# Low-rank adapted layer with polynomial terms and two SwiGLU blocks

A Trainium2 kernel in raw Bass, and a series of changes to it. Each change is traced through the code, then its result is given.

SP streams weight pieces into four slots of `raw`, while the pool queue gathers the LoRA rows by slot id and loads `su_raw`. ACT writes a rounded F32R copy of each operand, DVE subtracts it to get the low part, and PE forms most products from three matmuls. Most SwiGLU chunks use seven products `p1` to `p7` over the banks `BANK_A`, `BANK_B`, `BANK_C` and `BANK_E`, with partial sums copied by ACT and added by DVE in between. For the second SwiGLU, PE computes low-rank weight updates in banks 6, 7 and 0, and DVE adds them to the raw pieces before they are split. Counting semaphores order all of this across the queues.

## The inputs

The reference program's inputs, by name, type and shape:

~~~text
x: float32 [8, 128, 512]
itok_B_0_7: int32 [8]
itok_B_0_23: int32 [8]
L0_cond_W: float32 [512, 512]
L0_cond_Wr: float32 [8, 512]
L0_cond_A: float32 [8, 16, 512]
L0_cond_B: float32 [8, 512, 16]
L0_attn_up_w: float32 [128, 512]
L0_attn_gate_w: float32 [128, 512]
L0_attn_local_point: float32 [128]
L0_attn_local_approx_output: float32 [512, 128]
L0_attn_fuse_weight: float32 [512, 128, 6]
L0_attn_discount_factor: float32 [6]
L0_attn_ffn_gate_w: float32 [1248, 512]
L0_attn_ffn_up_w: float32 [1248, 512]
L0_attn_ffn_down_w: float32 [512, 1248]
L0_cond2_W: float32 [512, 512]
L0_cond2_b: float32 [512]
L0_cond2_lora_As: float32 [32, 512, 16]
L0_cond2_lora_Bs: float32 [32, 16, 512]
L0_ffn_w1: float32 [1376, 512]
L0_ffn_w3: float32 [1376, 512]
L0_ffn_w2: float32 [512, 1376]
L0_ffn_lora_A1: float32 [16, 512]
L0_ffn_lora_B1: float32 [1376, 16]
L0_ffn_lora_A3: float32 [16, 512]
L0_ffn_lora_B3: float32 [1376, 16]
L0_ffn_lora_A2: float32 [16, 1376]
L0_ffn_lora_B2: float32 [512, 16]
~~~

## The kernel

This version passes the check below. Parts that the changes do not touch are left out, as marked.

~~~python
from contextlib import ExitStack
import concourse.bass as bass
from concourse import mybir
ALU = mybir.AluOpType
ACT = mybir.ActivationFunctionType
AX = mybir.AxisListType
F32 = mybir.dt.float32
F32R = mybir.dt.float32r
I32 = mybir.dt.int32
BF16 = mybir.dt.bfloat16
P = 128
BATCH, SEQ, D = 8, 128, 512
TOKENS = BATCH * SEQ
HALVES = 2
N = TOKENS // HALVES
TILES = N // P
KC = D // P
EXPERTS, RANK = 8, 16
SLOTS = 32
ORDERS = 6
THD = 2.5
F1, F2 = 1248, 1376
C1, C2 = -(-F1 // P), -(-F2 // P)
SCALING = 2.0
LANG_BIAS = 5.0
BIG = 3.0e38
P_CW = 0
P_CA = P_CW + KC
P_CB = P_CA + 1
P_UP = P_CB + 1
P_GATE = P_UP + 1
P_AP = P_GATE + 1
P_FFN = P_AP + 1 + ORDERS
PHASES = (((0, 5), (5, 5)), ((0, 6), (6, 5)))
CLASSIC = (0, 2)
RING = 4
WARM = 39
KS = 96
LO_A = slice(64, 96)
LO_B = slice(32, 64)
SU_LOADS = 6
S2_B = 3 * D
KB = TILES * RANK
TOP, BOTTOM = slice(0, KB), slice(KB, 2 * KB)
S_WR = 0
S_LP = S_WR + KC * EXPERTS
S_B2 = S_LP + 1
S_DISC = S_B2 + KC
S_REV = S_DISC + ORDERS
S_IOTA = S_REV + EXPERTS
S_MASK = S_IOTA + EXPERTS
S_ID = S_MASK + TILES
S_COLS = S_ID + P
FIRST = ([("x", 0, 0), ("w", 0, 0)] + [("x", 0, c) for c in range(1, KC)]
         + [("w", 0, 1), ("x", 1, 0), ("x", 1, 1), ("w", 0, 2), ("x", 1, 2), ("x", 1, 3), ("w", 0, 3)])
OUTPUTS = ([(0, c, slice(0, N), KC + c) for c in range(KC)] + [(1, c, slice(0, N), c) for c in range(KC - 1)]
           + [(1, KC - 1, slice(0, N // 2), KC - 1), (1, KC - 1, slice(N // 2, N), KC)])
SLOT = [p % RING for p in range(P_FFN)]
P_CHUNK, P_HALF, P_FULL = ([], []), [], []
for _s in range(2):
    for _ph, (_c0, _n) in enumerate(PHASES[_s]):
        for _i in range(_n):
            P_CHUNK[_s].append(len(SLOT))
            SLOT += [0, 1] if _i % 2 == 0 else [3, 2]
        if _ph == 0:
            P_HALF.append(len(SLOT))
            SLOT += [2, 3, 0, 1, 2] if _s == 0 else [0, 1, 2, 3, 2, 3]
        else:
            P_FULL.append(len(SLOT))
            SLOT += [2, 3, 0, 1, 2]
    if _s == 0:
        P_S13 = len(SLOT)
        P_S2 = P_S13 + 1
        P_W2 = P_S2 + 4
        SLOT += [3, 0, 1, 2, 3, 0, 1, 2, 3]
PIECES = len(SLOT)
PLANE = 7 * 256
# ... lines 78 to 81 left out
RAWS = {"A11": (0, 2816), "A21": (256, 2560), "A12": (512, 2304), "A22": (768, 2048)}
SUMS = {"S1": 1024, "S2": 1280, "S3": 1536, "S4": 1792}
OPERAND = {"A11": (0, 1536), "A12": (256, 1280), "A22": (512, 1024),
# ... lines 85 to 87 left out
BANK_A, BANK_B, BANK_C, BANK_E = (2, 4), (3, 5), 1, 0
PASS = ((0, 2, 3, 1), (0, 4, 5, 1))
def x_count(h, c):
    return KC * h + c + 1
def place(s, c):
    for ph, (c0, n) in enumerate(PHASES[s]):
        if c0 <= c < c0 + n:
            return ph, c - c0, n
def build(nc, x, ids_b, slot_ids, small, pieces, lora_a, lora_b, stk_up, out):
    with ExitStack() as ctx:
        def sb(name, shape, dt=F32):
            return ctx.enter_context(nc.sbuf_tensor(name, shape, dt))
        def sem(name):
            return ctx.enter_context(nc.semaphore(name))
        AT = 16512
        SLOT_BYTES = 2 * N * 4
        HT_AT, G_AT = AT, AT + 14 * SLOT_BYTES
        sb("arena", [P, (26 * SLOT_BYTES + 64) // 4])
        HT = nc.alloc_sbuf_tensor_at("HT", [P, 7, 2, 2, N], F32R, offset=HT_AT)
        G = nc.alloc_sbuf_tensor_at("G", [P, 12, 2, N], F32R, offset=G_AT)
        HF = nc.alloc_sbuf_tensor_at("HF", [P, HALVES, KC, N], F32, offset=HT_AT + T2 * 2 * SLOT_BYTES)
        HF2 = [nc.alloc_sbuf_tensor_at(f"HF2{g}", [P, 2, N], F32, offset=G_AT + g * SLOT_BYTES) for g in (5, 7, 9, 11)]
        X = sb("X", [P, HALVES, KC, N])
        WU = sb("WU", [P, 2, 2, PLANE], F32R)
        DW = sb("DW", [P, 2, 2, N], F32R)
        raw = sb("raw", [P, 6, N])
        T = sb("T", [P, 8, N])
        ga_raw = sb("ga_raw", [P, BATCH * KC * RANK])
        sm = sb("sm", [P, S_COLS])
        idb = sb("idb", [P, BATCH], I32)
        idf = sb("idf", [P, BATCH])
        slot_i = sb("slot_i", [1, BATCH], I32)
        slot_f = sb("slot_f", [1, 3, BATCH])
        slot_ok = sb("slot_ok", [1, BATCH], I32)
        WR = sb("WR", [P, KC, 2, EXPERTS], F32R)
        warm = sb("warm", [P, P], BF16)
        unused = sb("unused", [P, 1])
        coef = sb("coef", [P, ORDERS])
        lang = sb("lang", [P, BATCH, EXPERTS])
        S13 = sb("S13", [KS, D], F32R)
        S2 = sb("S2", [KS, 4 * D], F32R)
        SU = sb("SU", [KS, 4 * P], F32R)
        su_raw = sb("su_raw", [KS, 4 * P])
        lg = sb("lg", [P, BATCH, EXPERTS])
        lg2 = sb("lg2", [P, BATCH, EXPERTS])
        eq = sb("eq", [P, 2, BATCH, EXPERTS])
        one1 = sb("one1", [P, BATCH, EXPERTS])
        one2 = sb("one2", [P, BATCH, EXPERTS])
        col = sb("col", [P, 8, BATCH])
        PS = ctx.enter_context(nc.psum_tensor("PS", [P, 8, N], F32))
        PB = [PS[:, i, :] for i in range(8)]
        raw_flat = raw[:].rearrange("p a n -> p (a n)")
        wu_flat = WU[:].rearrange("p a b n -> p (a b n)")
        def wu_at(k):
            return wu_flat[:, k:k + 2 * N].rearrange("p (b n) -> p b n", b=2)
        XS = [[HT[:, T2 + k // 2, k % 2] for k in range(KC)], [G[:, KC + k] for k in range(KC)]]
        CW = [G[:, k] for k in range(KC)]
        CA, CB, UPW, GATEW = G[:, 8], G[:, 9], DW[:, 0], DW[:, 1]
        GATED = [G[:, 10], G[:, 11]]
        APW = [wu_at(2 * N * m) for m in range(ORDERS + 1)]
        TERM = [[G[:, 2 * m + h] if m < ORDERS else DW[:, h] for m in range(ORDERS + 1)] for h in range(HALVES)]
        H = [[HT[:, (B11, B21)[c // 2], c % 2] for c in range(KC)], [HT[:, (B12, B22)[c // 2], c % 2] for c in range(KC)]]
# ... lines 150 to 153 left out
        MASKED = [wu_at(0), wu_at(2 * N)]
        gb_raw = T[:, 6:8, :]
        LT = T[0:2 * EXPERTS, 6:8, :]
        HFQ = [{B11: HF[:, 0, 0:2], B21: HF[:, 0, 2:4], B12: HF[:, 1, 0:2], B22: HF[:, 1, 2:4]},
               {B11: HF2[0][:], B21: HF2[1][:], B12: HF2[2][:], B22: HF2[3][:]}]
        LOGITS, LOWB, GATEST = (0, 2), (1, 6), (2, 0)
        LOGITST = LOGITS[0]
        BASE1 = ((3, 7, 4, 5), (0, 1, 2, 3))
        UPB, GATEB = (4, 6), (5, 7)
        APB = ((0, 1, 2, 3), (4, 5, 6, 7))
        CLASSB = (((0, 1), (2, 3)), ((4, 5), (0, 1)))
        DOWNB = ((4, 5, 6, 7), (0, 1, 2, 3))
        LOW2B = (4, 1)
        BASE2 = ((5, 6, 7, 0), (2, 3, 4, 5))
        x_in = [[sem(f"x_in{h}{c}") for c in range(KC)] for h in range(HALVES)]
        small_in = sem("small_in")
        ids_in = sem("ids_in")
        slots_in = sem("slots_in")
        raw_in = [sem(f"raw_in{s}") for s in range(RING)]
        lora_a_in, lora_b_in = sem("lora_a_in"), sem("lora_b_in")
# ... lines 174 to 241 left out
        def f32(ap):
            return ap.bitcast(F32)
        def raw_slot(p):
            k = (0, 1, 4, 5)[SLOT[p]]
            return raw[:, k, :]
        def raw_count(p):
            return 16 * SLOT[:p + 1].count(SLOT[p])
        def before_in_slot(p):
            return max(q for q in range(p) if SLOT[q] == SLOT[p])
        def term_count(h, m):
            return 2 * (m - 1) + h + 1
        def split_count(h, m):
            return 2 * h + m + 1 if m < 2 else 2 * m + h + 1
        def a2_part(h, part):
            return A2S[:, h, :].rearrange("p (k a b r) -> p k a b r", k=KC, a=2, b=TILES)[:, :, part]
        def a2_raw(h):
            return (ga_raw[:, h * KC * KB:(h + 1) * KC * KB]
                    .rearrange("p (b k r) -> p k b r", k=KC, b=TILES))
        def fast(s, c):
            return c if s == 0 else C1 + c - CLASSIC[1]
        def unit(s, c):
            return C1 * s + c
        def merge_of(c):
            return c if c < 6 else 12 + (c - 6)
        MERGE_HALF, MERGE_FULL = 6, 17
        def par(s, c):
            return place(s, c)[1] % 2
        def wu_set(s, c):
            return (par(s, c) + s) % 2
        def wu_prior(s, c):
            ph, i, _ = place(s, c)
            return c - 2 if i >= 2 or place(s, c - 1)[1] % 2 == 1 else (c - 1 if i == 0 else c - 3)
        def g_pair(s, c, part):
            i = place(s, c)[1]
            return G[:, 2 * i:2 * i + 2, part, :]
        def g_of(s, c, h):
            return G[:, 2 * place(s, c)[1] + h]
        def full_w(s, j):
            return DW[:, j] if j < 2 else wu_at(2 * PLANE * (1 - s) + 2 * N * (j - 2))
        block = ctx.enter_context(nc.Block())
        @block.sync
        def _(sp):
            for kind, h, c in FIRST:
                if kind == "x":
                    sp.dma_start(X[:, h, c, :], x[h, c]).then_inc(x_in[h][c], 16)
                else:
                    sp.dma_start(raw_slot(P_CW + c), pieces[P_CW + c]).then_inc(raw_in[SLOT[P_CW + c]], 16)
            for p in range(RING, PIECES):
                sp.wait_ge(w_ready, before_in_slot(p) + 1)
                sp.dma_start(raw_slot(p), pieces[p]).then_inc(raw_in[SLOT[p]], 16)
            for n, (h, c, cols, _) in enumerate(OUTPUTS):
                sp.wait_ge(out_ready, n + 1)
                sp.dma_start(out[h, c, :, cols], X[:, h, c, cols]).then_inc(out_done, 16)
            sp.wait_ge(out_done, 16 * len(OUTPUTS))
        @block.gpsimd
        def _(pool):
            pool.dma_start(sm[:], small).then_inc(small_in, 16)
            pool.dma_start(idb[:], ids_b).then_inc(ids_in, 16)
            pool.dma_start(slot_i[:], slot_ids).then_inc(slots_in, 16)
            pool.dma_start(su_raw[:], stk_up[0]).then_inc(su_in, 16)
            pool.wait_ge(slots_ok, 1)
            for b in range(BATCH):
                s = pool.value_load(slot_ok[0:1, b:b + 1], min_val=0, max_val=SLOTS - 1)
                pool.dma_start(ga_raw[:, b * KC * RANK:(b + 1) * KC * RANK], lora_a[s]).then_inc(lora_a_in, 16)
            pool.wait_ge(t_ready, 4)
            for b in range(BATCH):
                s = pool.value_load(slot_ok[0:1, b:b + 1], min_val=0, max_val=SLOTS - 1)
                for row in (b % TILES * RANK, KB + b % TILES * RANK):
                    pool.dma_start(gb_raw[row:row + RANK, b // TILES, :], lora_b[s]).then_inc(lora_b_in, 16)
            for q in range(1, SU_LOADS):
                pool.wait_ge(su_ready, q)
                pool.dma_start(su_raw[:], stk_up[q]).then_inc(su_in, 16)
        @block.scalar
        def _(act):
            def copy(o, i):
                return nc.scalar.activation(o, i, ACT.Copy)
            def x_hi(h, c):
                act.wait_ge(x_in[h][c], 16)
                copy(XS[h][c][:, 0, :], X[:, h, c, :]).then_inc(hi_x, 1)
            def w_hi(p, dst):
                act.wait_ge(raw_in[SLOT[p]], raw_count(p))
                copy(dst[:, 0, :], raw_slot(p)).then_inc(hi_w, 1)
            def gate_low(h):
                act.wait_ge(low_mul, h + 1)
                copy(GATED[h][:, 0, :], T[:, 2 + h, :]).then_inc(hi_low, 1)
            def base_hi(h, c):
# ... lines 328 to 331 left out
                hi.then_inc(hi_base, 1)
            act.wait_ge(warm_ready, 1)
            nc.scalar.activation(unused[:], warm[:, 0:1], ACT.Exp)
            for kind, h, c in FIRST:
# ... lines 336 to 339 left out
                else:
# ... lines 341 to 343 left out
                    act.wait_ge(small_in, 16)
                    copy(WR[:, :, 0, :], sm[:, S_WR:S_WR + KC * EXPERTS].rearrange("p (k e) -> p k e", k=KC)).then_inc(hi_wr, 1)
            w_hi(P_CA, CA)
            w_hi(P_CB, CB)
# ... lines 348 to 363 left out
            for m in range(ORDERS + 1):
                p = P_AP + m
                act.wait_ge(raw_in[SLOT[p]], raw_count(p))
                scale = coef[:, m - 1:m] if m else 1.0
                nc.scalar.activation(APW[m][:, 0, :], raw_slot(p), ACT.Copy, scale=scale).then_inc(hi_w, 1)
# ... lines 369 to 384 left out
            for m in range(2, ORDERS + 1):
                for h in range(HALVES):
                    term_hi(h, m)
            def t_hi(op, src, made, count):
                act.wait_ge(t_made, made)
                copy(HT[:, op, :, 0, :], src).then_inc(hi_t, 1)
            def part1_hi(s, c, free, n):
                act.wait_ge(free, n)
                p = P_CHUNK[s][c]
                if s == 0:
                    act.wait_ge(raw_in[SLOT[p]], raw_count(p))
                else:
                    act.wait_ge(merged, merge_of(c) + 1)
                k = par(s, c)
                copy(WU[:, wu_set(s, c), 0, PART1[k]], raw_flat[:, RAW1[k]]).then_inc(hi_w, 1)
            def part2_hi(s, c, free, n):
                act.wait_ge(free, n)
                act.wait_ge(sums_done, fast(s, c) + 1)
                k = par(s, c)
                copy(WU[:, wu_set(s, c), 0, PART2[k]], raw_flat[:, RAW2[k]]).then_inc(hi_w, 1)
            def half_hi(s, q):
                if q >= 2:
                    act.wait_ge(half_read, (0, 5)[s] + q - 1)
                p = P_HALF[s] + q
                if s == 0:
                    act.wait_ge(raw_in[SLOT[p]], raw_count(p))
                else:
                    act.wait_ge(merged, MERGE_HALF + q + 1)
                copy(DW[:, q % 2, 0, :], raw_slot(p)).then_inc(hi_w, 1)
            def full_hi(s, j):
                if j == 0:
                    act.wait_ge(half_read, (5, 11)[s])
                if j == 2:
                    act.wait_ge(p4_done, fast(s, (8, 9)[s]) + 1)
                p = P_FULL[s] + j
                if s == 0:
                    act.wait_ge(raw_in[SLOT[p]], raw_count(p))
                else:
                    act.wait_ge(merged, MERGE_FULL + j + 1)
                copy(full_w(s, j)[:, 0, :], raw_slot(p)).then_inc(hi_w, 1)
            def copy_ab(s, c, free, n):
                k = par(s, c)
                act.wait_ge(free, n)
                act.wait_ge(p1_done, fast(s, c) + 1)
                copy(PB[BANK_B[k]], PB[BANK_A[k]]).then_inc(copied_ab, 1)
            def copy_bc(s, c, free, n):
                act.wait_ge(free, n)
                act.wait_ge(p6_done, fast(s, c) + 1)
                copy(PB[BANK_C], PB[BANK_B[par(s, c)]]).then_inc(copied_bc, 1)
            def copy_e(s, c):
                if fast(s, c):
                    act.wait_ge(added_d, fast(s, c))
                act.wait_ge(p5_done, fast(s, c) + 1)
                copy(T[:, 4, :], PB[BANK_E]).then_inc(copied_e, 1)
            def silu_of(s, c, h, done, n, bank):
                act.wait_ge(done, n)
                if unit(s, c):
                    act.wait_ge(g_mul[h], unit(s, c))
                nc.scalar.activation(T[:, h, :], PB[bank], ACT.Silu).then_inc(silu[h], 1)
            def fast_silu(s, c, h):
                k = par(s, c)
                silu_of(s, c, h, (p2_done, p3_done)[h], fast(s, c) + 1, (BANK_A, BANK_B)[h][k])
            def g_hi(s, c):
                for h in range(HALVES):
                    act.wait_ge(g_mul[h], unit(s, c) + 1)
                copy(g_pair(s, c, 0), T[:, 2:4, :]).then_inc(hi_g, 1)
            def steady(s, c):
                part1_hi(s, c + 1, p4_done, fast(s, wu_prior(s, c + 1)) + 1)
                copy_bc(s, c, g_mul[0], unit(s, c))
                g_hi(s, c - 1)
                copy_e(s, c)
                part2_hi(s, c + 1, p4_done, fast(s, wu_prior(s, c + 1)) + 1)
                fast_silu(s, c, 0)
                copy_ab(s, c + 1, silu[1], unit(s, c - 1) + 1)
                fast_silu(s, c, 1)
            def su_hi(q):
                act.wait_ge(su_in, 16 * (q + 1))
                if q:
                    act.wait_ge(merge_done, merge_of(2 * q - 1) + 1)
                copy(SU[:], su_raw[:]).then_inc(hi_su, 1)
            act.wait_ge(upgate_done, 4)
            t_hi(T1, HFQ[0][B11], 1, 1)
# ... lines 467 to 478 left out
            fast_silu(0, 0, 0)
            copy_ab(0, 1, res_added, 6)
            fast_silu(0, 0, 1)
            for c in range(1, 4):
                steady(0, c)
            copy_bc(0, 4, g_mul[0], 4)
            half_hi(0, 0)
            g_hi(0, 3)
            copy_e(0, 4)
            fast_silu(0, 4, 0)
            half_hi(0, 1)
            fast_silu(0, 4, 1)
            g_hi(0, 4)
            half_hi(0, 2)
            half_hi(0, 3)
            half_hi(0, 4)
# ... lines 495 to 501 left out
            fast_silu(0, 5, 0)
            copy_ab(0, 6, pass_added, 7)
            fast_silu(0, 5, 1)
            for c in range(6, 9):
                steady(0, c)
            copy_bc(0, 9, g_mul[0], 9)
            full_hi(0, 0)
            g_hi(0, 8)
            copy_e(0, 9)
            full_hi(0, 1)
            fast_silu(0, 9, 0)
            full_hi(0, 2)
            fast_silu(0, 9, 1)
            g_hi(0, 9)
            full_hi(0, 3)
            full_hi(0, 4)
            act.wait_ge(raw_in[SLOT[P_S13]], raw_count(P_S13))
            copy(S13[:], raw_slot(P_S13)[0:KS]).then_inc(hi_w, 1)
            for k in range(4):
                act.wait_ge(raw_in[SLOT[P_S2 + k]], raw_count(P_S2 + k))
                copy(S2[:, k * D:(k + 1) * D], raw_slot(P_S2 + k)[0:KS]).then_inc(hi_w, 1)
            def x1_hi(h):
                act.wait_ge(down1_done, KC * (h + 1))
                for c in range(KC):
                    act.wait_ge(x1_done, KC * h + c + 1)
                    copy(XS2[h][c][:, 0, :], X[:, h, c, :]).then_inc(hi_x1, 1)
# ... lines 528 to 538 left out
            def low_hi(h):
                act.wait_ge(low_mul, HALVES + h + 1)
                copy(MASKED[h][:, 0, :], T[:, h, :]).then_inc(hi_low, 1)
                copy(MASKED[h][BOTTOM, 1, :], T[TOP, h, :]).then_inc(stacked_low, 1)
# ... lines 543 to 548 left out
            def classic_hi(c, k):
                at = 0 if par(1, c) == 0 else 2048
                k = k if par(1, c) == 0 else 1 - k
                copy(WU[:, wu_set(1, c), 0, k * N:(k + 1) * N], raw_flat[:, at + k * N:at + (k + 1) * N]).then_inc(hi_w, 1)
            def classic_silu(c, h):
                silu_of(1, c, h, classic_done, 4 * c + 2 * h + 1, CLASSB[c][h][0])
# ... lines 555 to 631 left out
        def _(dve):
            steps = [0]
            def step(ins):
                steps[0] += 1
                ins.then_inc(dve_step, 1)
                dve.wait_ge(dve_step, steps[0])
            V = nc.vector
            def lo(dst, full, hi):
                return V.tensor_tensor(dst, full, f32(hi), ALU.subtract)
            def x_lo(h, c):
                dve.wait_ge(hi_x, KC * h + c + 1)
                lo(XS[h][c][:, 1, :], X[:, h, c, :], XS[h][c][:, 0, :]).then_inc(x_ready, 1)
            def w_lo(p, dst):
                dve.wait_ge(hi_w, p + 1)
                lo(dst[:, 1, :], raw_slot(p), dst[:, 0, :]).then_inc(w_ready, 1)
            def small_col(a, n=1):
                return sm[:, a:a + n]
            full = [P, BATCH, EXPERTS]
            def over_e(ap):
                return ap.unsqueeze(2).to_broadcast(full)
# ... lines 652 to 686 left out
            def base_lo(h, c):
                dve.wait_ge(hi_base, KC * h + c + 1)
                lo(H[h][c][:, 1, :], PB[BASE1[h][c]][:], H[h][c][:, 0, :]).then_inc(base_ready, 1)
# ... lines 690 to 740 left out
            def term_lo(h, m):
                dve.wait_ge(hi_term, split_count(h, m))
                src = T[:, 4 + 2 * h + m % 2, :] if m else PB[UPB[h]][:]
                lo(TERM[h][m][:, 1, :], src, TERM[h][m][:, 0, :]).then_inc(term_ready, 1)
# ... lines 745 to 764 left out
            def t_add(dst, a, b):
                V.tensor_tensor(dst, a, b, ALU.subtract).then_inc(t_made, 1)
            def t_lo(op, src, n):
                dve.wait_ge(hi_t, n)
                lo(HT[:, op, :, 1, :], src, HT[:, op, :, 0, :]).then_inc(t_ready, 1)
            def raws(s, c, name):
                a = RAWS[name][par(s, c)]
                return raw_flat[:, a:a + 256]
            def sum_at(name):
                return raw_flat[:, SUMS[name]:SUMS[name] + 256]
# ... lines 775 to 792 left out
            def part1_lo(s, c):
                dve.wait_ge(hi_w, P_CHUNK[s][c] + 1)
                k, w = par(s, c), WU[:, wu_set(s, c)]
                lo(w[:, 1, PART1[k]], raw_flat[:, RAW1[k]], w[:, 0, PART1[k]]).then_inc(w_ready, 1)
            def part2_lo(s, c):
                dve.wait_ge(hi_w, P_CHUNK[s][c] + 2)
                k, w = par(s, c), WU[:, wu_set(s, c)]
                lo(w[:, 1, PART2[k]], raw_flat[:, RAW2[k]], w[:, 0, PART2[k]]).then_inc(w_ready, 1)
            def half_lo(s, q):
                w_lo(P_HALF[s] + q, DW[:, q % 2])
            def full_lo(s, j):
                w_lo(P_FULL[s] + j, full_w(s, j))
            def add_b(s, c):
                bank = PB[BANK_B[par(s, c)]]
                dve.wait_ge(copied_bc, fast(s, c) + 1)
                dve.wait_ge(copied_e, fast(s, c) + 1)
                V.tensor_tensor(bank, bank, T[:, 4, :], ALU.add).then_inc(added_b, 1)
            def add_d(s, c):
                dve.wait_ge(p7_done, fast(s, c) + 1)
                V.tensor_tensor(T[:, 5, :], PB[BANK_C], T[:, 4, :], ALU.add).then_inc(added_d, 1)
            def mul0(s, c):
                dve.wait_ge(p4_done, fast(s, c) + 1)
                dve.wait_ge(silu[0], unit(s, c) + 1)
                V.tensor_tensor(T[:, 2, :], PB[BANK_C], T[:, 0, :], ALU.mult).then_inc(g_mul[0], 1)
            def mul1(s, c):
                dve.wait_ge(added_d, fast(s, c) + 1)
                dve.wait_ge(silu[1], unit(s, c) + 1)
                V.tensor_tensor(T[:, 3, :], T[:, 5, :], T[:, 1, :], ALU.mult).then_inc(g_mul[1], 1)
            def g_lo(s, c):
                dve.wait_ge(hi_g, unit(s, c) + 1)
                lo(g_pair(s, c, 1), T[:, 2:4, :], g_pair(s, c, 0)).then_inc(g_ready, 1)
            def steady(s, c):
                mul0(s, c - 1)
                if s and c % 2 == 0:
                    su_lo(c // 2 + 1)
                sums(s, c + 1)
                part1_lo(s, c + 1)
                g_lo(s, c - 1)
                add_b(s, c)
                add_d(s, c)
                part2_lo(s, c + 1)
            def pass_add(s, ph):
                for n, bank in enumerate(PASS[ph]):
                    o, h = 2 * ph + n // 2, n % 2
                    dve.wait_ge(pass_done, 8 * s + 4 * ph + n + 1)
                    V.tensor_tensor(X[:, h, o, :], PB[bank], X[:, h, o, :], ALU.add).then_inc(pass_added, 1)
            def su_lo(q):
                dve.wait_ge(hi_su, q + 1)
                V.tensor_tensor(SU[LO_B], su_raw[LO_B], f32(SU[LO_B]), ALU.subtract).then_inc(su_ready, 1)
            def merge_chunk(c):
                p = P_CHUNK[1][c]
                for k in range(2):
                    dve.wait_ge(raw_in[SLOT[p + k]], raw_count(p + k))
                dve.wait_ge(merge_done, merge_of(c) + 1)
                at = 0 if par(1, c) == 0 else 2048
                dst = raw_flat[:, at:at + 2 * N]
                update = PS[:, 6:8, :].rearrange("p b n -> p (b n)")
                V.scalar_tensor_tensor(dst, update, SCALING, dst, ALU.mult, ALU.add).then_inc(merged, 1)
            def merge_piece(p, n, bank):
                dve.wait_ge(raw_in[SLOT[p]], raw_count(p))
                dve.wait_ge(merge_done, n + 1)
                V.scalar_tensor_tensor(raw_slot(p), PB[bank], SCALING, raw_slot(p), ALU.mult, ALU.add).then_inc(merged, 1)
            def merge_half(q):
                merge_piece(P_HALF[1] + q, MERGE_HALF + q, 7)
            def merge_full(j):
                merge_piece(P_FULL[1] + j, MERGE_FULL + j, (6, 7, 6, 7, 0)[j])
            for k in range(2):
                V.tensor_tensor(HF[:, 1, 2 * k:2 * k + 2, :], f32(HT[:, (B12, B22)[k], :, 0, :]),
                                f32(HT[:, (B12, B22)[k], :, 1, :]), ALU.add).then_inc(dve_step, 1)
            steps[0] += 2
            q1 = HFQ[0]
            dve.wait_ge(dve_step, steps[0])
# ... lines 865 to 878 left out
            for h in range(HALVES):
                for c in range(KC):
                    dve.wait_ge(approx_done, KC * h + c + 1)
                    V.tensor_tensor(X[:, h, c, :], PB[APB[h][c]][:], X[:, h, c, :], ALU.add).then_inc(res_added, 1)
            sums(0, 1)
            part1_lo(0, 1)
            add_b(0, 0)
            add_d(0, 0)
            part2_lo(0, 1)
            mul1(0, 0)
            for c in range(1, 4):
                steady(0, c)
                mul1(0, c)
            mul0(0, 3)
            half_lo(0, 0)
            g_lo(0, 3)
            add_b(0, 4)
            add_d(0, 4)
            half_lo(0, 1)
            mul1(0, 4)
            mul0(0, 4)
            g_lo(0, 4)
            half_lo(0, 2)
            half_lo(0, 3)
            pass_add(0, 0)
# ... lines 904 to 929 left out
            dve.wait_ge(hi_w, P_S13 + 1)
            V.tensor_tensor(S13[LO_A], raw_slot(P_S13)[LO_A], f32(S13[LO_A]), ALU.subtract).then_inc(w_ready, 1)
            for k in range(4):
                dve.wait_ge(hi_w, P_S2 + k + 1)
                rows, cols = LO_A if k < 3 else LO_B, slice(k * D, (k + 1) * D)
                V.tensor_tensor(S2[rows, cols], raw_slot(P_S2 + k)[rows], f32(S2[rows, cols]), ALU.subtract).then_inc(w_ready, 1)
            def x1(h):
                for c in range(KC):
                    dve.wait_ge(down1_done, KC * h + c + 1)
                    V.tensor_tensor(X[:, h, c, :], PB[DOWNB[h][c]][:], X[:, h, c, :], ALU.add).then_inc(x1_done, 1)
                for c in range(KC):
                    dve.wait_ge(hi_x1, KC * h + c + 1)
# ... lines 942 to 961 left out
            def base2_lo(h, c):
                dve.wait_ge(hi_base, KC * (HALVES + h) + c + 1)
                lo(H[h][c][:, 1, :], q2[((B11, B21), (B12, B22))[h][c // 2]][:, c % 2, :], H[h][c][:, 0, :]).then_inc(base_ready, 1)
# ... lines 965 to 970 left out
            def classic_mul(c, h):
                dve.wait_ge(classic_done, 4 * c + 2 * h + 2)
                dve.wait_ge(silu[h], unit(1, c) + 1)
                V.tensor_tensor(T[:, 2 + h, :], PB[CLASSB[c][h][1]], T[:, h, :], ALU.mult).then_inc(g_mul[h], 1)
# ... lines 975 to 1024 left out
                    merge_half(0)
                mul1(1, c)
            mul0(1, 4)
            half_lo(1, 0)
            g_lo(1, 4)
            add_b(1, 5)
            merge_half(1)
            add_d(1, 5)
            half_lo(1, 1)
            mul1(1, 5)
            mul0(1, 5)
            g_lo(1, 5)
            merge_half(2)
            half_lo(1, 2)
            merge_half(3)
            half_lo(1, 3)
            pass_add(1, 0)
            merge_half(4)
            half_lo(1, 4)
            merge_half(5)
            half_lo(1, 5)
            merge_chunk(6)
            sums(1, 6)
            part1_lo(1, 6)
# ... lines 1049 to 1059 left out
            for c in range(7, 10):
                steady(1, c)
                if c < 9:
                    merge_chunk(c + 2)
                else:
                    merge_full(0)
                mul1(1, c)
            mul0(1, 9)
            full_lo(1, 0)
            merge_full(1)
            full_lo(1, 1)
            g_lo(1, 9)
            merge_full(2)
            add_b(1, 10)
            full_lo(1, 2)
            merge_full(3)
            add_d(1, 10)
            full_lo(1, 3)
            mul1(1, 10)
            mul0(1, 10)
            g_lo(1, 10)
            merge_full(4)
            full_lo(1, 4)
            for n, (h, c, cols, bank) in enumerate(OUTPUTS):
                dve.wait_ge(down2_done, n + 1)
                V.tensor_tensor(X[:, h, c, cols], PB[bank][:, cols], X[:, h, c, cols], ALU.add).then_inc(out_ready, 1)
        @block.tensor
        def _(pe):
            def product(o, w, xx, cols, start, stop):
                pe.matmul(o, w[:, 1, cols], xx[:, 0, :], start=start, stop=False)
                pe.matmul(o, w[:, 0, cols], xx[:, 1, :], start=False, stop=False)
                return pe.matmul(o, w[:, 0, cols], xx[:, 0, :], start=False, stop=stop)
            def chunk(k):
                return slice(k * P, (k + 1) * P)
            def logits(h, k):
# ... lines 1095 to 1103 left out
                if k == KC - 1:
                    mm.then_inc(logits_t_done, 1)
            def transpose_logits():
                for h in range(HALVES):
                    pe.wait_ge(logits_copied, HALVES)
                    for t in range(TILES):
                        a = (TILES * h + t) * 2 * EXPERTS
                        mm = pe.transpose(PB[LOGITST][:, a:a + 2 * EXPERTS], LT[:, h, chunk(t)],
                                          sm[0:2 * EXPERTS, S_ID:S_ID + 2 * EXPERTS])
                mm.then_inc(logits_done, 1)
            def low_rank(h, w, bank, ready, count, between=None):
                for k in range(KC):
                    if k == KC - 1 and between:
# ... lines 1117 to 1129 left out
            def add_low(h, banks, w, low, n):
                pe.wait_ge(low_ready, n)
                for o in range(KC):
                    product(PB[banks[o]][:], w, low, chunk(o), False, True).then_inc(base_done, 1)
# ... lines 1134 to 1162 left out
            def transpose_both():
                pe.wait_ge(logits_read, 1)
                for h in range(HALVES):
                    transpose_gates(h)
# ... lines 1167 to 1196 left out
            def piece_ready(s, c, k):
                pe.wait_ge(w_ready, P_CHUNK[s][c] + k + 1)
# ... lines 1199 to 1206 left out
            def p1(s, c, free, n):
                piece_ready(s, c, 0)
                pe.wait_ge(free, n)
                fast_product(s, c, "A11", B11, PB[BANK_A[par(s, c)]], True).then_inc(p1_done, 1)
            def p5(s, c, free, n, t=0):
                piece_ready(s, c, 1)
                pe.wait_ge(free, n)
                if t:
                    pe.wait_ge(t_ready, t)
                fast_product(s, c, "S1", T1, PB[BANK_E], True).then_inc(p5_done, 1)
            def p6(s, c, t=0):
                piece_ready(s, c, 1)
                pe.wait_ge(copied_ab, fast(s, c) + 1)
                if t:
                    pe.wait_ge(t_ready, t)
                fast_product(s, c, "S2", T2, PB[BANK_B[par(s, c)]], False).then_inc(p6_done, 1)
            def p2(s, c):
                pe.wait_ge(copied_ab, fast(s, c) + 1)
                fast_product(s, c, "A12", B21, PB[BANK_A[par(s, c)]], False).then_inc(p2_done, 1)
            def p7(s, c, t=0):
                pe.wait_ge(copied_bc, fast(s, c) + 1)
                if t:
                    pe.wait_ge(t_ready, t)
                fast_product(s, c, "S3", T3, PB[BANK_C], False).then_inc(p7_done, 1)
            def p3(s, c):
                pe.wait_ge(added_b, fast(s, c) + 1)
                fast_product(s, c, "S4", B22, PB[BANK_B[par(s, c)]], False).then_inc(p3_done, 1)
            def p4(s, c, t=0):
                pe.wait_ge(added_d, fast(s, c) + 1)
                if t:
                    pe.wait_ge(t_ready, t)
                fast_product(s, c, "A22", T4, PB[BANK_C], False).then_inc(p4_done, 1)
            def fast_chunk(s, c, after, e_free=None, next_free=None, t=(0, 0, 0, 0)):
                p6(s, c, t[1])
                p5(s, c, *(e_free or (copied_e, fast(s, c))), t=t[0])
                p2(s, c)
                p7(s, c, t[2])
                after()
                if next_free:
                    p1(s, c + 1, *next_free)
                p3(s, c)
                p4(s, c, t[3])
            def nothing():
                pass
            def half_step(s, n, ready=None):
                count = PHASES[s][0][1]
                ph, j = n // count, n % count
                pe.wait_ge(w_ready, P_HALF[s] + n // 2 + 1)
                pe.wait_ge(g_ready, unit(s, j) + 1)
                for k, bank in enumerate(PASS[ph]):
                    if j == 0:
                        pe.wait_ge(*ready[k])
                    a = n % 2 * 2 * P + k // 2 * P
                    mm = product(PB[bank], DW[:, n // 2 % 2], g_of(s, j, k % 2), slice(a, a + P), j == 0, j == count - 1)
                    if j == count - 1:
                        mm.then_inc(pass_done, 1)
                if n % 2:
                    if j == count - 1:
                        pe.wait_ge(pass_done, 8 * s + 4 * ph + 4)
                        pe.nop().then_inc(half_read, 1)
                    else:
                        mm.then_inc(half_read, 1)
            def down(s, h, j, done):
                c0, n = PHASES[s][1]
                pe.wait_ge(w_ready, P_FULL[s] + j + 1)
                pe.wait_ge(g_ready, unit(s, c0 + j) + 1)
                for o in range(KC):
                    mm = product(PB[DOWNB[h][o]], full_w(s, j), g_of(s, c0 + j, h), chunk(o), j == 0, j == n - 1)
                    if j == n - 1:
                        mm.then_inc(done, 1)
            def merge_mm(c):
                even = par(1, c) == 0
                pe.wait_ge(su_ready, c // 2 + 1)
                for d in range(KC):
                    bank = PB[6 + (d // 2 if even else 1 - d // 2)].rearrange("p (k a n) -> p a k n", k=2, a=2)[:, d % 2]
                    mm = pe.matmul(bank, S13[:, chunk(d)], SU[:, c % 2 * 2 * P:(c % 2 + 1) * 2 * P], start=True, stop=True)
                mm.then_inc(merge_done, 1)
            def merge_up(c):
                if c:
                    pe.wait_ge(merged, merge_of(c))
                merge_mm(c)
            def merge_half(q):
                pe.wait_ge(merged, MERGE_HALF + q)
                for k in range(2):
                    n = 2 * q + k
                    ph, j = n // 6, n % 6
                    mm = pe.matmul(PB[7][:, k * 256:(k + 1) * 256], S2[:, chunk(j)],
                                   S2[:, S2_B + ph * 256:S2_B + (ph + 1) * 256], start=True, stop=True)
                mm.then_inc(merge_done, 1)
            def merge_full(j):
                pe.wait_ge(merged, MERGE_FULL + max(j - 1, 0))
                bank = (6, 7, 6, 7, 0)[j]
                if bank == BANK_E:
                    pe.wait_ge(copied_e, fast(1, 10) + 1)
                pe.matmul(PB[bank], S2[:, chunk(6 + j)], S2[:, S2_B:S2_B + D], start=True, stop=True).then_inc(merge_done, 1)
            p1(0, 0, res_added, 3)
            p5(0, 0, res_added, 1, t=1)
            p6(0, 0, 3)
            p2(0, 0)
            p7(0, 0, 4)
            p1(0, 1, res_added, 5)
# ... lines 1308 to 1325 left out
            def low_rank2(h):
                bank = PB[LOW2B[h]]
                pe.wait_ge(lora_ready, h + 1)
                for k in range(KC):
# ... lines 1330 to 1335 left out
                    if k == 0:
                        pe.matmul(bank[TOP, :], both[:, TOP], XS2[h][k][:, 1, :], start=False, stop=False,
                                  skip_group_check=True)
                mm.then_inc(low_done, 1)
            def add_low2(h):
                pe.wait_ge(low_ready, HALVES + h + 1)
                pe.wait_ge(stacked_low, h + 1)
                for o in range(KC):
                    pe.matmul(PB[BASE2[h][o]][:], B2S[:, h, 1, chunk(o)], MASKED[h][:, 1, :], start=False, stop=False)
                    pe.matmul(PB[BASE2[h][o]][:], B2S[:, h, 0, chunk(o)], MASKED[h][:, 0, :], start=False,
                              stop=True).then_inc(base_done, 1)
            pe.wait_ge(x1_done, 1)
            low_rank2(0)
# ... lines 1349 to 1353 left out
            def merge_first():
                pe.wait_ge(w_ready, P_S13 + 1)
                for k in range(2):
                    pe.wait_ge(base_ready, HALVES * KC + k + 2)
                merge_up(0)
            base(XS2[1], BASE2[1], W2, P_W2, [(x1_done, KC + 3), (x1_done, KC + 4), (low_mul, HALVES + 1), (base_ready, 2 * KC + 1)],
                 merge_first)
            add_low2(1)
            merge_up(1)
            def classic(c, h, k, free, n):
                piece_ready(1, c, 1)
                pe.wait_ge(free, n)
                w = WU[:, wu_set(1, c)]
                for d in range(KC):
                    if c == 0 and k == 0:
                        pe.wait_ge(base_ready, (HALVES + h) * KC + d + 1)
                    a = 2 * (d // 2) + k
                    a = (a if par(1, c) == 0 else 3 - a) * 256 + d % 2 * P
                    mm = product(PB[CLASSB[c][h][k]], w, H[h][d], slice(a, a + P), d == 0, d == KC - 1)
                mm.then_inc(classic_done, 1)
            classic(0, 0, 0, base_ready, HALVES * KC + 4)
            classic(0, 0, 1, low_mul, HALVES + 2)
            merge_up(2)
            classic(0, 1, 0, base_ready, 3 * KC + 1)
            classic(0, 1, 1, base_ready, 3 * KC + 2)
            classic(1, 0, 0, base_ready, 3 * KC + 3)
            classic(1, 0, 1, base_ready, 3 * KC + 4)
            merge_up(3)
            classic(1, 1, 0, silu[0], unit(1, 0) + 1)
            p1(1, 2, silu[1], unit(1, 0) + 1)
# ... lines 1384 to 1390 left out
            last = unit(1, 5) + 1
            ready = [[(copied_e, fast(1, 5) + 1), (silu[0], last - 1), (silu[1], last - 1), (g_mul[0], last)],
                     [(pass_added, 8 + 1), (silu[0], last), (silu[1], last), (pass_added, 8 + 4)]]
            for n in range(12):
                if n in (2, 4, 6):
                    merge_half(2 + n // 2)
                if n == 8:
                    merge_up(6)
                if n == 10:
                    merge_up(7)
                if n == 11:
                    p1(1, 6, pass_added, 8 + 2)
                half_step(1, n, ready[n // 6])
            fast_chunk(1, 6, lambda: merge_up(8), (pass_added, 8 + 5), (pass_added, 8 + 6))
            for c in range(7, 9):
                fast_chunk(1, c, lambda: merge_up(c + 2), next_free=(silu[0], unit(1, c - 1) + 1))
            fast_chunk(1, 9, lambda: merge_full(0), next_free=(silu[0], unit(1, 8) + 1))
            def merge_rest():
                for j in range(1, 5):
                    merge_full(j)
            fast_chunk(1, 10, merge_rest)
            pe.wait_ge(merged, MERGE_FULL + 4)
            for j in range(5):
                down(1, 0, j, down2_done)
            for h, o, cols, bank in OUTPUTS[KC:]:
                if bank >= KC:
                    pe.wait_ge(out_ready, 1)
                for j in range(5):
                    mm = product(PB[bank][:, cols], full_w(1, j), g_of(1, 6 + j, h)[:, :, cols], chunk(o), j == 0, j == 4)
                mm.then_inc(down2_done, 1)
def kernel(**inputs):
    import numpy as np
# ... lines 1423 to 1425 left out
    def by_chunk(w):
        return w.T.reshape(-1, P, w.shape[0]).transpose(1, 0, 2)
    def padded(w, rows):
        return np.concatenate([w, np.zeros((rows - w.shape[0],) + w.shape[1:], w.dtype)])
    def wide(w):
        return np.concatenate([w, np.zeros((w.shape[0], D - w.shape[1]), w.dtype)], axis=1)
# ... lines 1432 to 1492 left out
    for name, v in arrays.items():
        v = np.ascontiguousarray(v)
        given[f"in_{name}"] = v
        args.append(nc.dram_tensor(f"in_{name}", v.shape, mybir.dt.from_np(v.dtype), kind="ExternalInput").ap())
    args.append(nc.dram_tensor("out_x", (HALVES, KC, P, N), F32, kind="ExternalOutput").ap())
# ... lines 1498 to 1501 left out
~~~

## The check

Each version is built for the chip and then run in the instruction-level simulator with its race detector on. The run must end, and the outputs must be finite and agree with the reference within bounds. A version can fail by a data race (a PSUM bank conflict among them), a semaphore race, a deadlock, NaN or inf, wrong values, a read of memory that it has not written, or a refusal by the build. The simulator fills memory that was never written with NaN and refuses most reads of bytes that still belong to an earlier tile.

## Change 1, to the kernel above

This one passes the check and is taken as given; some later changes start from it.

~~~diff
--- before.py
+++ after.py
@@ -64,7 +64,7 @@
             SLOT += [0, 1] if _i % 2 == 0 else [3, 2]
         if _ph == 0:
             P_HALF.append(len(SLOT))
-            SLOT += [2, 3, 0, 1, 2] if _s == 0 else [0, 1, 2, 3, 2, 3]
+            SLOT += [2, 3, 2, 3, 2] if _s == 0 else [0, 1, 2, 3, 2, 3]
         else:
             P_FULL.append(len(SLOT))
             SLOT += [2, 3, 0, 1, 2]
@@ -102,7 +102,7 @@
         AT = 16512
         SLOT_BYTES = 2 * N * 4
         HT_AT, G_AT = AT, AT + 14 * SLOT_BYTES
-        sb("arena", [P, (26 * SLOT_BYTES + 64) // 4])
+        sb("arena", [P, 26 * SLOT_BYTES // 4])
         HT = nc.alloc_sbuf_tensor_at("HT", [P, 7, 2, 2, N], F32R, offset=HT_AT)
         G = nc.alloc_sbuf_tensor_at("G", [P, 12, 2, N], F32R, offset=G_AT)
         HF = nc.alloc_sbuf_tensor_at("HF", [P, HALVES, KC, N], F32, offset=HT_AT + T2 * 2 * SLOT_BYTES)
@@ -164,6 +164,7 @@
         CLASSB = (((0, 1), (2, 3)), ((4, 5), (0, 1)))
         DOWNB = ((4, 5, 6, 7), (0, 1, 2, 3))
         LOW2B = (4, 1)
+        MERGEB = (6, 7, 6, 7, 0)
         BASE2 = ((5, 6, 7, 0), (2, 3, 4, 5))
         x_in = [[sem(f"x_in{h}{c}") for c in range(KC)] for h in range(HALVES)]
         small_in = sem("small_in")
@@ -298,11 +299,11 @@
             pool.dma_start(sm[:], small).then_inc(small_in, 16)
             pool.dma_start(idb[:], ids_b).then_inc(ids_in, 16)
             pool.dma_start(slot_i[:], slot_ids).then_inc(slots_in, 16)
-            pool.dma_start(su_raw[:], stk_up[0]).then_inc(su_in, 16)
             pool.wait_ge(slots_ok, 1)
             for b in range(BATCH):
                 s = pool.value_load(slot_ok[0:1, b:b + 1], min_val=0, max_val=SLOTS - 1)
                 pool.dma_start(ga_raw[:, b * KC * RANK:(b + 1) * KC * RANK], lora_a[s]).then_inc(lora_a_in, 16)
+            pool.dma_start(su_raw[:], stk_up[0]).then_inc(su_in, 16)
             pool.wait_ge(t_ready, 4)
             for b in range(BATCH):
                 s = pool.value_load(slot_ok[0:1, b:b + 1], min_val=0, max_val=SLOTS - 1)
@@ -855,7 +856,7 @@
             def merge_half(q):
                 merge_piece(P_HALF[1] + q, MERGE_HALF + q, 7)
             def merge_full(j):
-                merge_piece(P_FULL[1] + j, MERGE_FULL + j, (6, 7, 6, 7, 0)[j])
+                merge_piece(P_FULL[1] + j, MERGE_FULL + j, MERGEB[j])
             for k in range(2):
                 V.tensor_tensor(HF[:, 1, 2 * k:2 * k + 2, :], f32(HT[:, (B12, B22)[k], :, 0, :]),
                                 f32(HT[:, (B12, B22)[k], :, 1, :]), ALU.add).then_inc(dve_step, 1)
@@ -1038,8 +1039,8 @@
             half_lo(1, 2)
             merge_half(3)
             half_lo(1, 3)
+            merge_half(4)
             pass_add(1, 0)
-            merge_half(4)
             half_lo(1, 4)
             merge_half(5)
             half_lo(1, 5)
@@ -1063,17 +1064,17 @@
                     merge_chunk(c + 2)
                 else:
                     merge_full(0)
+                    merge_full(1)
                 mul1(1, c)
             mul0(1, 9)
             full_lo(1, 0)
-            merge_full(1)
+            g_lo(1, 9)
+            add_b(1, 10)
+            merge_full(2)
             full_lo(1, 1)
-            g_lo(1, 9)
-            merge_full(2)
-            add_b(1, 10)
+            add_d(1, 10)
+            merge_full(3)
             full_lo(1, 2)
-            merge_full(3)
-            add_d(1, 10)
             full_lo(1, 3)
             mul1(1, 10)
             mul0(1, 10)
@@ -1295,10 +1296,7 @@
                 mm.then_inc(merge_done, 1)
             def merge_full(j):
                 pe.wait_ge(merged, MERGE_FULL + max(j - 1, 0))
-                bank = (6, 7, 6, 7, 0)[j]
-                if bank == BANK_E:
-                    pe.wait_ge(copied_e, fast(1, 10) + 1)
-                pe.matmul(PB[bank], S2[:, chunk(6 + j)], S2[:, S2_B:S2_B + D], start=True, stop=True).then_inc(merge_done, 1)
+                pe.matmul(PB[MERGEB[j]], S2[:, chunk(6 + j)], S2[:, S2_B:S2_B + D], start=True, stop=True).then_inc(merge_done, 1)
             p1(0, 0, res_added, 3)
             p5(0, 0, res_added, 1, t=1)
             p6(0, 0, 3)
@@ -1373,8 +1371,8 @@
                 mm.then_inc(classic_done, 1)
             classic(0, 0, 0, base_ready, HALVES * KC + 4)
             classic(0, 0, 1, low_mul, HALVES + 2)
+            classic(0, 1, 0, base_ready, 3 * KC + 1)
             merge_up(2)
-            classic(0, 1, 0, base_ready, 3 * KC + 1)
             classic(0, 1, 1, base_ready, 3 * KC + 2)
             classic(1, 0, 0, base_ready, 3 * KC + 3)
             classic(1, 0, 1, base_ready, 3 * KC + 4)
@@ -1394,9 +1392,9 @@
             for n in range(12):
                 if n in (2, 4, 6):
                     merge_half(2 + n // 2)
-                if n == 8:
+                if n == 7:
                     merge_up(6)
-                if n == 10:
+                if n == 9:
                     merge_up(7)
                 if n == 11:
                     p1(1, 6, pass_added, 8 + 2)
@@ -1404,11 +1402,12 @@
             fast_chunk(1, 6, lambda: merge_up(8), (pass_added, 8 + 5), (pass_added, 8 + 6))
             for c in range(7, 9):
                 fast_chunk(1, c, lambda: merge_up(c + 2), next_free=(silu[0], unit(1, c - 1) + 1))
-            fast_chunk(1, 9, lambda: merge_full(0), next_free=(silu[0], unit(1, 8) + 1))
-            def merge_rest():
-                for j in range(1, 5):
-                    merge_full(j)
-            fast_chunk(1, 10, merge_rest)
+            def merge_two(j):
+                merge_full(j)
+                merge_full(j + 1)
+            fast_chunk(1, 9, lambda: merge_two(0), next_free=(silu[0], unit(1, 8) + 1))
+            fast_chunk(1, 10, lambda: merge_two(2))
+            merge_full(4)
             pe.wait_ge(merged, MERGE_FULL + 4)
             for j in range(5):
                 down(1, 0, j, down2_done)
~~~

## Change 2, on top of change 1

~~~diff
--- before.py
+++ after.py
@@ -113,21 +113,21 @@
         raw = sb("raw", [P, 6, N])
         T = sb("T", [P, 8, N])
         ga_raw = sb("ga_raw", [P, BATCH * KC * RANK])
+        S13 = sb("S13", [KS, D], F32R)
+        S2 = sb("S2", [KS, 4 * D], F32R)
+        SU = sb("SU", [KS, 4 * P], F32R)
+        su_raw = sb("su_raw", [KS, 4 * P])
+        WR = sb("WR", [P, KC, 2, EXPERTS], F32R)
         sm = sb("sm", [P, S_COLS])
         idb = sb("idb", [P, BATCH], I32)
         idf = sb("idf", [P, BATCH])
         slot_i = sb("slot_i", [1, BATCH], I32)
         slot_f = sb("slot_f", [1, 3, BATCH])
         slot_ok = sb("slot_ok", [1, BATCH], I32)
-        WR = sb("WR", [P, KC, 2, EXPERTS], F32R)
         warm = sb("warm", [P, P], BF16)
         unused = sb("unused", [P, 1])
         coef = sb("coef", [P, ORDERS])
         lang = sb("lang", [P, BATCH, EXPERTS])
-        S13 = sb("S13", [KS, D], F32R)
-        S2 = sb("S2", [KS, 4 * D], F32R)
-        SU = sb("SU", [KS, 4 * P], F32R)
-        su_raw = sb("su_raw", [KS, 4 * P])
         lg = sb("lg", [P, BATCH, EXPERTS])
         lg2 = sb("lg2", [P, BATCH, EXPERTS])
         eq = sb("eq", [P, 2, BATCH, EXPERTS])
@@ -303,7 +303,7 @@
             for b in range(BATCH):
                 s = pool.value_load(slot_ok[0:1, b:b + 1], min_val=0, max_val=SLOTS - 1)
                 pool.dma_start(ga_raw[:, b * KC * RANK:(b + 1) * KC * RANK], lora_a[s]).then_inc(lora_a_in, 16)
-            pool.dma_start(su_raw[:], stk_up[0]).then_inc(su_in, 16)
+            pool.dma_start(su_raw[:], stk_up[0], accum_op=ALU.add).then_inc(su_in, 16)
             pool.wait_ge(t_ready, 4)
             for b in range(BATCH):
                 s = pool.value_load(slot_ok[0:1, b:b + 1], min_val=0, max_val=SLOTS - 1)
@@ -1296,6 +1296,8 @@
                 mm.then_inc(merge_done, 1)
             def merge_full(j):
                 pe.wait_ge(merged, MERGE_FULL + max(j - 1, 0))
+                if MERGEB[j] == BANK_E:
+                    pe.wait_ge(copied_e, fast(1, 10) + 1)
                 pe.matmul(PB[MERGEB[j]], S2[:, chunk(6 + j)], S2[:, S2_B:S2_B + D], start=True, stop=True).then_inc(merge_done, 1)
             p1(0, 0, res_added, 3)
             p5(0, 0, res_added, 1, t=1)
~~~

The change moves five tensor allocations earlier, makes the first load of `su_raw` an accumulating DMA, and adds a wait on `copied_e` before the bank-0 matmul in `merge_full`. Two things are to be checked: whether `copied_e` reaches `fast(1, 10) + 1` without needing `merge_full(4)`, and whether `su_raw` holds defined zeros when the DMA with `accum_op=ALU.add` reads it.

`MERGEB` is (6, 7, 6, 7, 0), so only `merge_full(4)` meets `MERGEB[j] == BANK_E`. `fast(1, 10)` is 10 + 10 - 2 = 18, so the new wait is for `copied_e` at 19. `merge_full(4)` follows `fast_chunk(1, 10, lambda: merge_two(2))`, whose `p3(1, 10)` waits for `added_b` at 19, and `add_b(1, 10)` itself waits for `copied_e` at 19. The count is there when PE arrives.

`su_raw` is reserved by `sb`, which writes nothing, and its new position changes only its address. In the version it starts from, the DMA of `stk_up[0]` was a plain copy that supplied the first contents. With `accum_op=ALU.add` the transfer reads its destination before it writes, as the Trainium skill's DMA page states.

The other loads of `su_raw` wait for `su_ready` at 1 or more. That needs `su_lo(0)`, hence `su_hi(0)`, hence `su_in` at 16 from this very DMA. Its read therefore meets unwritten bytes of `su_raw`; on a chip, leftover SBUF contents would be added to the weights.

Verdict: it reads memory that it has not written, or goes out of bounds.

Result: the version read memory that it had not written, or went out of bounds.

~~~text
RuntimeError: Attempt to read data for sbuf tensor su_raw (id: 23) accessed memory that's uninitialized
~~~

## Change 3, on top of change 1

This one passes the check and is taken as given; a later change starts from it.

~~~diff
--- before.py
+++ after.py
@@ -113,21 +113,21 @@
         raw = sb("raw", [P, 6, N])
         T = sb("T", [P, 8, N])
         ga_raw = sb("ga_raw", [P, BATCH * KC * RANK])
+        S13 = sb("S13", [KS, D], F32R)
+        S2 = sb("S2", [KS, 4 * D], F32R)
+        SU = sb("SU", [KS, 4 * P], F32R)
+        su_raw = sb("su_raw", [KS, 4 * P])
+        WR = sb("WR", [P, KC, 2, EXPERTS], F32R)
         sm = sb("sm", [P, S_COLS])
         idb = sb("idb", [P, BATCH], I32)
         idf = sb("idf", [P, BATCH])
         slot_i = sb("slot_i", [1, BATCH], I32)
         slot_f = sb("slot_f", [1, 3, BATCH])
         slot_ok = sb("slot_ok", [1, BATCH], I32)
-        WR = sb("WR", [P, KC, 2, EXPERTS], F32R)
         warm = sb("warm", [P, P], BF16)
         unused = sb("unused", [P, 1])
         coef = sb("coef", [P, ORDERS])
         lang = sb("lang", [P, BATCH, EXPERTS])
-        S13 = sb("S13", [KS, D], F32R)
-        S2 = sb("S2", [KS, 4 * D], F32R)
-        SU = sb("SU", [KS, 4 * P], F32R)
-        su_raw = sb("su_raw", [KS, 4 * P])
         lg = sb("lg", [P, BATCH, EXPERTS])
         lg2 = sb("lg2", [P, BATCH, EXPERTS])
         eq = sb("eq", [P, 2, BATCH, EXPERTS])
@@ -303,7 +303,9 @@
             for b in range(BATCH):
                 s = pool.value_load(slot_ok[0:1, b:b + 1], min_val=0, max_val=SLOTS - 1)
                 pool.dma_start(ga_raw[:, b * KC * RANK:(b + 1) * KC * RANK], lora_a[s]).then_inc(lora_a_in, 16)
-            pool.dma_start(su_raw[:], stk_up[0]).then_inc(su_in, 16)
+            nc.gpsimd.memset(su_raw[:],0.0).then_inc(warm_ready,1)
+            pool.wait_ge(warm_ready,2)
+            pool.dma_start(su_raw[:], stk_up[0], accum_op=ALU.add).then_inc(su_in, 16)
             pool.wait_ge(t_ready, 4)
             for b in range(BATCH):
                 s = pool.value_load(slot_ok[0:1, b:b + 1], min_val=0, max_val=SLOTS - 1)
@@ -856,7 +858,7 @@
             def merge_half(q):
                 merge_piece(P_HALF[1] + q, MERGE_HALF + q, 7)
             def merge_full(j):
-                merge_piece(P_FULL[1] + j, MERGE_FULL + j, MERGEB[j])
+                merge_piece(P_FULL[1] + j, MERGE_FULL + j, (6, 7, 6, 7, 0)[j])
             for k in range(2):
                 V.tensor_tensor(HF[:, 1, 2 * k:2 * k + 2, :], f32(HT[:, (B12, B22)[k], :, 0, :]),
                                 f32(HT[:, (B12, B22)[k], :, 1, :]), ALU.add).then_inc(dve_step, 1)
@@ -1039,8 +1041,8 @@
             half_lo(1, 2)
             merge_half(3)
             half_lo(1, 3)
+            pass_add(1, 0)
             merge_half(4)
-            pass_add(1, 0)
             half_lo(1, 4)
             merge_half(5)
             half_lo(1, 5)
@@ -1296,6 +1298,8 @@
                 mm.then_inc(merge_done, 1)
             def merge_full(j):
                 pe.wait_ge(merged, MERGE_FULL + max(j - 1, 0))
+                if MERGEB[j] == BANK_E:
+                    pe.wait_ge(copied_e, fast(1, 10) + 1)
                 pe.matmul(PB[MERGEB[j]], S2[:, chunk(6 + j)], S2[:, S2_B:S2_B + D], start=True, stop=True).then_inc(merge_done, 1)
             p1(0, 0, res_added, 3)
             p5(0, 0, res_added, 1, t=1)
~~~

## Change 4, on top of change 1

~~~diff
--- before.py
+++ after.py
@@ -113,21 +113,21 @@
         raw = sb("raw", [P, 6, N])
         T = sb("T", [P, 8, N])
         ga_raw = sb("ga_raw", [P, BATCH * KC * RANK])
+        S13 = sb("S13", [KS, D], F32R)
+        S2 = sb("S2", [KS, 4 * D], F32R)
+        SU = sb("SU", [KS, 4 * P], F32R)
+        su_raw = sb("su_raw", [KS, 4 * P])
+        WR = sb("WR", [P, KC, 2, EXPERTS], F32R)
         sm = sb("sm", [P, S_COLS])
         idb = sb("idb", [P, BATCH], I32)
         idf = sb("idf", [P, BATCH])
         slot_i = sb("slot_i", [1, BATCH], I32)
         slot_f = sb("slot_f", [1, 3, BATCH])
         slot_ok = sb("slot_ok", [1, BATCH], I32)
-        WR = sb("WR", [P, KC, 2, EXPERTS], F32R)
         warm = sb("warm", [P, P], BF16)
         unused = sb("unused", [P, 1])
         coef = sb("coef", [P, ORDERS])
         lang = sb("lang", [P, BATCH, EXPERTS])
-        S13 = sb("S13", [KS, D], F32R)
-        S2 = sb("S2", [KS, 4 * D], F32R)
-        SU = sb("SU", [KS, 4 * P], F32R)
-        su_raw = sb("su_raw", [KS, 4 * P])
         lg = sb("lg", [P, BATCH, EXPERTS])
         lg2 = sb("lg2", [P, BATCH, EXPERTS])
         eq = sb("eq", [P, 2, BATCH, EXPERTS])
@@ -1296,7 +1296,10 @@
                 mm.then_inc(merge_done, 1)
             def merge_full(j):
                 pe.wait_ge(merged, MERGE_FULL + max(j - 1, 0))
-                pe.matmul(PB[MERGEB[j]], S2[:, chunk(6 + j)], S2[:, S2_B:S2_B + D], start=True, stop=True).then_inc(merge_done, 1)
+                bank = (6, 7, 6, 7, 0)[j]
+                if bank == BANK_E:
+                    pe.wait_ge(copied_e, fast(1, 10) + 1)
+                pe.matmul(PB[bank], S2[:, chunk(6 + j)], S2[:, S2_B:S2_B + D], start=True, stop=True).then_inc(merge_done, 1)
             p1(0, 0, res_added, 3)
             p5(0, 0, res_added, 1, t=1)
             p6(0, 0, 3)
@@ -1371,8 +1374,8 @@
                 mm.then_inc(classic_done, 1)
             classic(0, 0, 0, base_ready, HALVES * KC + 4)
             classic(0, 0, 1, low_mul, HALVES + 2)
+            merge_up(2)
             classic(0, 1, 0, base_ready, 3 * KC + 1)
-            merge_up(2)
             classic(0, 1, 1, base_ready, 3 * KC + 2)
             classic(1, 0, 0, base_ready, 3 * KC + 3)
             classic(1, 0, 1, base_ready, 3 * KC + 4)
~~~

The change moves five tensor allocations, writes the bank tuple inside `merge_full` with a `copied_e` wait for bank 0, and issues `merge_up(2)` before `classic(0, 1, 0)`. Two things are to be checked: whether `merged` and `su_ready` reach the counts `merge_up(2)` awaits without needing `classic(0, 1, 0)`, and whether ACT reaches `copy_e(1, 10)` without needing `merge_full(4)`.

`merge_up(2)` waits for `merged` at `merge_of(2)` = 2 and for `su_ready` at 2 // 2 + 1 = 2. `merge_chunk(0)` and `merge_chunk(1)` supply the first, after `merge_done` at 1 and 2 from `merge_up(0)` and `merge_up(1)`, both earlier on PE. `su_lo(1)` supplies the second through `su_hi(1)`, which waits for `su_in` at 32 and `merge_done` at 2. None of these waits names `classic_done`, and the printed kernel has `merge_up(2)` at this same place on PE, with the same ACT and DVE steps around it. The matmuls go to banks 6 and 7, while `CLASSB` uses 0 to 5.

`copy_e(1, 10)` waits for `added_d` at 18 and `p5_done` at 19, neither of which comes from `merge_full(4)`. `add_b(1, 10)` waits for `copied_e` at 19, and `p3(1, 10)` waits for that sum.

`merge_full(4)` stands behind `p3(1, 10)` in PE's program, so the new wait is already met there. The local tuple holds the same banks as `MERGEB`, which DVE reads.

Verdict: it passes the check.

Result: the version passed the check.

## Change 5, on top of change 3

~~~diff
--- before.py
+++ after.py
@@ -858,7 +858,7 @@
             def merge_half(q):
                 merge_piece(P_HALF[1] + q, MERGE_HALF + q, 7)
             def merge_full(j):
-                merge_piece(P_FULL[1] + j, MERGE_FULL + j, (6, 7, 6, 7, 0)[j])
+                merge_piece(P_FULL[1] + j, MERGE_FULL + j, MERGEB[j])
             for k in range(2):
                 V.tensor_tensor(HF[:, 1, 2 * k:2 * k + 2, :], f32(HT[:, (B12, B22)[k], :, 0, :]),
                                 f32(HT[:, (B12, B22)[k], :, 1, :]), ALU.add).then_inc(dve_step, 1)
@@ -1041,8 +1041,8 @@
             half_lo(1, 2)
             merge_half(3)
             half_lo(1, 3)
+            merge_half(4)
             pass_add(1, 0)
-            merge_half(4)
             half_lo(1, 4)
             merge_half(5)
             half_lo(1, 5)
@@ -1066,17 +1066,17 @@
                     merge_chunk(c + 2)
                 else:
                     merge_full(0)
-                    merge_full(1)
                 mul1(1, c)
             mul0(1, 9)
             full_lo(1, 0)
+            merge_full(1)
+            full_lo(1, 1)
             g_lo(1, 9)
+            merge_full(2)
             add_b(1, 10)
-            merge_full(2)
-            full_lo(1, 1)
+            full_lo(1, 2)
+            merge_full(3)
             add_d(1, 10)
-            merge_full(3)
-            full_lo(1, 2)
             full_lo(1, 3)
             mul1(1, 10)
             mul0(1, 10)
~~~

The change uses `MERGEB` in the DVE `merge_full`, puts `merge_half(4)` before `pass_add(1, 0)`, and interleaves the DVE `merge_full` calls differently with `full_lo`, `g_lo`, `add_b` and `add_d`. Two things are to be checked: whether the `merged` counts awaited in `merge_two(2)` are reachable before `p3(1, 10)` issues, and whether each `full_lo` finds its `hi_w` count reachable in ACT's order.

Between `p7(1, 10)` and `p3(1, 10)`, `merge_two(2)` waits for `merged` at 18 and 19, given by DVE's `merge_full(0)` and `merge_full(1)`. Their `merge_done` counts, 18 and 19, come from `merge_two(0)` in chunk 9. Ahead of `merge_full(1)` stand `mul1(1, 9)`, `mul0(1, 9)` and `full_lo(1, 0)`. The multiplies need products of chunk 9; `full_hi(1, 0)` needs `half_read` at 11, from half step 11, and `merged` at 18. None needs `p3(1, 10)`.

`full_hi(1, j)` waits for `merged` at 18 + j, and DVE has `merge_full(j)` ahead of `full_lo(1, j)` for every j. For j = 2 it also needs `p4_done` at 18, which `mul0(1, 9)` has awaited. ACT's queue is the printed kernel's, and that kernel's DVE block has this same order from `merge_full(0)` to `full_lo(1, 4)`.

On PE `merge_full(4)` follows `p4(1, 10)`; only DVE's `merge_full(4)`, behind `add_d(1, 10)`, awaits it. `merge_half(4)` needs `merge_done` at 11, which PE gives before half step 4.

Verdict: it passes the check.

Result: the version passed the check.
